# A change to a kernel

A Trainium2 kernel in raw Bass. Each change is traced through the code before it is run; then its result is given, and at the end why.

## The inputs

From the reference program:

~~~python
kernel_name = 'mk_adaln_ffn_d1_seqx_r4_c89a0a'
_drawn_inputs = setup_inputs
def setup_inputs(seed: int=0):
    np.random.seed(seed)
    _w = jnp.asarray
    def _rec_inputs():
        import jax
        import jax.numpy as jnp
        _rk = jax.random.key(seed)
        x = 7.22e-05 + 1 * jax.random.normal(jax.random.fold_in(_rk, 1), (16, 256, 512), jnp.float32)
        _lenS = 256 - jax.random.randint(jax.random.fold_in(_rk, 7), (16,), 0, max(1, 256 // 4) + 1, jnp.int32)
        _lenS2 = 256 - jax.random.randint(jax.random.fold_in(_rk, 8), (16,), 0, max(1, 256 // 4) + 1, jnp.int32)
        cond_2048 = jax.random.bernoulli(jax.random.fold_in(_rk, 11), 0.5063, (16, 512)).astype(jnp.float32)
        return (x, cond_2048)
    x, cond_2048 = _rec_inputs()
    def _L0_cond_setup():
        import jax, jax.numpy as jnp
        import numpy as np
        NH = 8
        NEG = -1e+30
        key = jax.random.key(seed)
        k1, k2, k3, k4 = jax.random.split(key, 4)
        B, D, T = (4, 256, 512)
        x = jax.random.normal(k1, (B, D, T), dtype=jnp.float32)
        mask = jax.random.randint(k2, (B, T), 0, 2).astype(jnp.float32)
        lim = float(np.sqrt(6.0 / (D + D)))
        Wq = jax.random.uniform(k3, (D, D), dtype=jnp.float32, minval=-lim, maxval=lim)
        Wo = jax.random.uniform(k4, (D, D), dtype=jnp.float32, minval=-lim, maxval=lim)
        return {'x': x, 'mask': mask, 'Wq': Wq, 'Wo': Wo}
    _L0_cond_all = _L0_cond_setup()
    _L0_cond_in = {k: v for k, v in _L0_cond_all.items() if k in ('Wq', 'Wo')}
    del _L0_cond_all
    def _L0_ffn_setup():
        import jax, jax.numpy as jnp
        import numpy as np
        B, S, D, I, E, K = (4, 256, 512, 256, 8, 2)
        key = jax.random.key(seed)
        ks = jax.random.split(key, 7)
        def w(k, shape, fan_in):
            return jax.random.normal(k, shape, dtype=jnp.float32) * fan_in ** (-0.5)
        return {'hidden_states': jax.random.normal(ks[0], (B, S, D), dtype=jnp.float32), 'router_w': w(ks[1], (D, E), D), 'gate_up_w': w(ks[2], (E, D, 2 * I), D), 'down_w': w(ks[3], (E, I, D), I), 'shared_gate_w': w(ks[4], (D, I), D), 'shared_up_w': w(ks[5], (D, I), D), 'shared_down_w': w(ks[6], (I, D), I)}
    _L0_ffn_all = _L0_ffn_setup()
    _L0_ffn_in = {k: v for k, v in _L0_ffn_all.items() if k in ('router_w', 'gate_up_w', 'down_w', 'shared_gate_w', 'shared_up_w', 'shared_down_w')}
    del _L0_ffn_all
    return {'x': x, 'cond_2048': cond_2048, 'L0_cond_Wq': _L0_cond_in['Wq'], 'L0_cond_Wo': _L0_cond_in['Wo'], 'L0_ffn_router_w': _L0_ffn_in['router_w'], 'L0_ffn_gate_up_w': _L0_ffn_in['gate_up_w'], 'L0_ffn_down_w': _L0_ffn_in['down_w'], 'L0_ffn_shared_gate_w': _L0_ffn_in['shared_gate_w'], 'L0_ffn_shared_up_w': _L0_ffn_in['shared_up_w'], 'L0_ffn_shared_down_w': _L0_ffn_in['shared_down_w']}
def setup_inputs(seed=0):
    import zlib
    import numpy as np
    out = dict(_drawn_inputs(seed))
    spreads = {}
    factors = {}
    for name, (base, spread) in spreads.items():
        noise = np.random.default_rng([zlib.crc32(name.encode()), seed]).standard_normal(out[name].shape)
        drawn = base * np.exp(spread * noise) if base else spread * noise
        out[name] = jnp.asarray(drawn.astype(out[name].dtype))
    for name, factor in factors.items():
        out[name] = (out[name] * factor).astype(out[name].dtype)
    return out
~~~

## The kernel

This version passes the check below. Parts that the changes do not touch are left out, as marked.

~~~python
from contextlib import ExitStack
import numpy as np
import concourse.bass as bass
from concourse import mybir
ALU = mybir.AluOpType
ACT = mybir.ActivationFunctionType
AX = mybir.AxisListType
F32 = mybir.dt.float32
F32R = mybir.dt.float32r
I32 = mybir.dt.int32
P = 128
BANK = 512
DK = 32
NEG = -1e30
LOWEST = -3.0e38
FIRST, MIDDLE, LAST = range(3)
MISC = [("k1_0", 0, 0), ("q1_0", 1, 1), ("k1_1", 2, 0), ("prev_ctx1_1", 3, 1), ("q1_1", 4, 0), ("max0_1", 4, 1), ("next_q0", 5, 0),
        ("prev_normed1", 6, 1), ("prev_hid0", 6, 0), ("prev_hid1", 7, 1), ("k1_2", 9, 1),
        ("q1_2", 10, 0), ("prev_hidT0", 10, 1), ("ctx0_0", 11, 0), ("k1_3", 12, 1), ("max1_0", 12, 0),
        ("q1_3", 13, 1), ("prev_hidT1", 14, 0),
        ("k0_0", 16, 0), ("q0_0", 17, 1), ("k0_1", 18, 0), ("ctx0_1", 19, 1), ("q0_1", 20, 0), ("max1_1", 20, 1),
        ("normed0", 22, 1), ("prev_router", 22, 0), ("next_q1", 23, 0), ("k0_2", 25, 1), ("q0_2", 26, 0),
        ("ctx1_0", 27, 0), ("k0_3", 28, 1), ("next_max0_0", 28, 0), ("q0_3", 29, 1)]
MISC_SETUP = [("wqT", 0), ("woT", 1), ("maskT", 0), ("q0", 0)]     + [(f"s0{c}_{h}", i) for h in range(4) for i, c in enumerate("kq")] + [("q1", 0), ("max0", 1)]
MISC_TAIL = [("tail_ctx1", 0), ("tail_normed", 1), ("tail_hid0", 0), ("tail_hid1", 1), ("tail_hidT0", 1),
             ("tail_hidT1", 0), ("tail_router", 1)]
BANK_OF = dict([(m[0], m[-1]) for m in MISC + MISC_SETUP + MISC_TAIL])
def misc_list(kind):
    return [m for m in MISC
            if not (kind == FIRST and m[0].startswith("prev"))
            and not (kind == LAST and (m[0].startswith("next") or m[0][:2] in ("k0", "q0")))]
def in_bank(uses, name):
    return [m[0] for m in uses if m[-1] == BANK_OF[name]]
def misc_count(b, kind, name):
    before = len(in_bank(MISC_SETUP, name))
    if kind != FIRST:
        before = before + len(in_bank(misc_list(FIRST), name)) + len(in_bank(misc_list(MIDDLE), name)) * (b - 1)
    return before + in_bank(misc_list(kind), name).index(name)
def setup_count(name):
    return in_bank(MISC_SETUP, name).index(name)
def tail_count(rows, name):
    return len(in_bank(MISC_SETUP, name)) + len(in_bank(misc_list(FIRST), name)) + len(in_bank(misc_list(LAST), name)) \
        + len(in_bank(misc_list(MIDDLE), name)) * (rows - 2) + in_bank(MISC_TAIL, name).index(name)
def fp32r(value):
    return float((np.float32(value).view(np.uint32) & np.uint32(0xFFFFF000)).view(np.float32))
def build(nc, x, cond, wq, wo, router_w, gate_up_w, down_w, sh_gate_w, sh_up_w, sh_down_w, out, stop_after=9):
    B, D, T = x.shape
    E, _, F2 = gate_up_w.shape
    I = F2 // 2
    KD = D // P
    KT = T // P
    NQ = T // P
    G = D // P
    TOKENS = B * D
    TT = TOKENS // P
    SCALE = float(DK) ** -0.5
    assert T == BANK and KD == G == 2
    ctx = ExitStack()
    with ctx:
        def sb(name, shape, dt=F32):
            return ctx.enter_context(nc.sbuf_tensor(name, shape, dt))
        def sem(name):
            return ctx.enter_context(nc.semaphore(name))
        bank = [ctx.enter_context(nc.psum_tensor(f"bank{i}", [P, BANK], F32)) for i in range(8)]
        hidden = nc.dram_tensor("hidden_dram", [TOKENS, T], F32)
# ... lines 66 to 72 left out
        def sb(name, shape, dt=F32):
            return attention.enter_context(nc.sbuf_tensor(name, shape, dt))
        HPU = 4
        NJ = HPU * NQ
        BIAS_ROWS = 5
        MASK_ONE = 2.0 ** 50
        MASK_NEG = fp32r(NEG / SCALE / BIAS_ROWS / MASK_ONE)
        R_MASK, R_MAX = 3 * DK, 3 * DK + BIAS_ROWS
        K_MAX, K_ALL = R_MAX, R_MAX + 2
# ... lines 82 to 96 left out
        vals = [sb(f"vals{g}", [P, NQ, HPU, 2 * DK]) for g in range(G)]
        row_max = [sb(f"row_max{g}", [P, NJ]) for g in range(G)]
        max_hi = sb("max_hi", [2 * NQ, P], F32R)
        max_lo = sb("max_lo", [2 * NQ, P], F32R)
# ... lines 101 to 113 left out
        ident_ready = sem("ident_ready")
        ones_ready = sem("ones_ready")
        written = [sem(f"misc_written{i}") for i in range(2)]
        emptied = [sem(f"misc_emptied{i}") for i in range(2)]
        vals_ready = sem("vals_ready")
        cols_cleared = sem("cols_cleared")
        mask_copied = sem("mask_copied")
        cols_ready = sem("cols_ready")
        qm_ready = sem("qm_ready")
        hi_ready = sem("hi_ready")
        logits_written = sem("logits_written")
        logits_reduced = sem("logits_reduced")
        max_hi_ready = sem("max_hi_ready")
        keys_written = sem("keys_written")
        probs_ready = sem("probs_ready")
        weighed = sem("weighed")
        ctx_copied = sem("ctx_copied")
        inv_ready = sem("inv_ready")
        hidden_stored = sem("hidden_stored")
        pool_waits_passed = sem("pool_waits_passed")
        sp_waits_passed = sem("sp_waits_passed")
        block = attention.enter_context(nc.Block())
        def rows(eng, body):
            body(0, FIRST)
            with eng.Fori(1, B - 1) as b:
                body(b, MIDDLE)
            body(B - 1, LAST)
        def is_int(n, m):
            return isinstance(n, int) and n == m
        def tail(name):
            return tail_count(B, name)
        def four(m):
            return m[:, :].rearrange("p (k c) -> p k c", c=P)
        @block.sync
        def _(sp):
            def load_max(b, g, two, name, count):
                i = BANK_OF[name]
                sp.wait_ge(emptied[i], count + 1)
                for i, part in enumerate((max_hi, max_lo)):
                    dst = q_stack[g][R_MAX + i:R_MAX + i + 1, 2 * two:2 * two + 2, :]
                    sp.dma_start(dst.bitcast(F32).rearrange("o h (q p) -> o (h q) p", p=P), part[:, :].bitcast(F32))\
                        .then_inc(max_loaded[g], 16)
            def store_hidden(b, copied):
                for i in range(2):
                    sp.wait_ge(emptied[i], copied[i])
                    sp.sem_inc(sp_waits_passed, 1)
                sp.dma_start(hidden[bass.ds(b * D, D), :].rearrange("(k p) t -> p k t", p=P), hid[:, :, :])\
                    .then_inc(hidden_stored, 16)
            sp.sem_inc(hidden_stored, 16)
            sp.dma_start(w_nat[:, 0, :, :], wq.rearrange("(m p) d -> p m d", p=P)).then_inc(weights_loaded[0], 16)
            sp.dma_start(x_row[:, :, :], x[0].rearrange("(k p) t -> p k t", p=P)).then_inc(x_loaded, 16)
            sp.dma_start(mask_nat[:, :], cond.rearrange("b (q p) -> (b q) p", p=P)).then_inc(mask_loaded, 16)
            sp.dma_start(w_nat[:, 1, :, :], wo.rearrange("(m p) d -> p m d", p=P)).then_inc(weights_loaded[1], 16)
            sp.dma_start(router_sb[:, :, :], router_w.rearrange("(k p) e -> p k e", p=P)).then_inc(router_loaded, 16)
            load_max(0, 0, 0, "max0", setup_count("max0"))
            for dst, src in zip(shared_in, (sh_gate_w, sh_up_w)):
                sp.dma_start(dst[:, :, :], src.rearrange("(k p) i -> p k i", p=P)).then_inc(shared_loaded, 16)
            sp.dma_start(shared_out[:, :, :], sh_down_w.rearrange("(k p) d -> p k d", p=P)).then_inc(shared_loaded, 16)
            def body(b, kind):
                if kind != LAST:
                    sp.wait_ge(qm_ready, 2 * b + 2)
                    sp.sem_inc(sp_waits_passed, 1)
                    sp.dma_start(x_row[:, :, :], x[bass.ds(b + 1, 1)].rearrange("o (k p) t -> p (o k) t", p=P))\
                        .then_inc(x_loaded, 16)
                load_max(b, 0, 1, "max0_1", misc_count(b, kind, "max0_1"))
                if kind != FIRST:
                    store_hidden(b - 1, [misc_count(b, kind, f"prev_hid{i}") + 1 for i in range(2)])
                load_max(b, 1, 0, "max1_0", misc_count(b, kind, "max1_0"))
                load_max(b, 1, 1, "max1_1", misc_count(b, kind, "max1_1"))
                if kind != LAST:
                    load_max(b + 1, 0, 0, "next_max0_0", misc_count(b, kind, "next_max0_0"))
            rows(sp, body)
            store_hidden(B - 1, [tail(f"tail_hid{i}") + 1 for i in range(2)])
            sp.wait_ge(hidden_stored, 16 * B + 16)
        @block.gpsimd
        def _(pool):
            nc.gpsimd.memset(ident[:, :], 0.0).then_inc(ident_cleared, 1)
            pool.wait_ge(ident_cleared, 1)
            nc.gpsimd.affine_select(out=ident[:, :], in_=ident[:, :], compare_op=ALU.not_equal, fill=1.0,
                                    base=0, pattern=[[-1, P]], channel_multiplier=1).then_inc(ident_ready, 1)
            def split(b, g, name, copied):
                u = 2 * b + g
                if not is_int(u, 0):
                    pool.wait_ge(cols_ready, 4 * u)
                    pool.sem_inc(pool_waits_passed, 1)
                nc.gpsimd.tensor_copy(mask_now[:, :], mask_cols[:, bass.ds(b * NQ, NQ)]).then_inc(mask_copied, 1)
                pool.wait_ge(mask_copied, u + 1)
                pool.wait_ge(emptied[BANK_OF[name]], copied)
                nc.gpsimd.tensor_tensor(qm[:, :, :], q_nat[:, :, :],
                                        mask_now[:, :].unsqueeze(2).broadcast_to([P, NQ, P]), ALU.mult)\
                    .then_inc(qm_ready, 1)
                m = mask_now[:, :].unsqueeze(2).unsqueeze(3).broadcast_to([P, NQ, HPU, BIAS_ROWS])
                nc.gpsimd.tensor_scalar(q_cols[g][:, :, :, R_MASK:R_MAX], m, MASK_ONE, None, ALU.mult)\
                    .then_inc(cols_ready, 1)
                nc.gpsimd.tensor_scalar(k_cols[g][:, :, :, R_MASK:R_MAX], m, -MASK_NEG, MASK_NEG, ALU.mult, ALU.add)\
                    .then_inc(cols_ready, 1)
                pool.wait_ge(hi_ready, 4 * u + 4)
                whole = qm[:, :, :].rearrange("p k (h d) -> p k h d", h=HPU)
                for cols, at in ((q_cols[g], DK), (k_cols[g], 2 * DK)):
                    nc.gpsimd.tensor_tensor(cols[:, :, :, at:at + DK], whole, q_cols[g][:, :, :, 0:DK], ALU.subtract)\
                        .then_inc(cols_ready, 1)
            def values(u, g, steps_before):
                if steps_before is not None:
                    pool.wait_ge(weighed, steps_before)
                    pool.sem_inc(pool_waits_passed, 1)
                nc.gpsimd.tensor_copy(vals[g][:, :, :, 0:DK], q_nat[:, :, :].rearrange("p k (h d) -> p k h d", h=HPU))\
                    .then_inc(vals_ready, 1)
            pool.wait_ge(cols_cleared, 4)
            pool.wait_ge(emptied[BANK_OF["maskT"]], setup_count("maskT") + 1)
            split(0, 0, "q0", setup_count("q0") + 1)
            values(0, 0, None)
            split(0, 1, "q1", setup_count("q1") + 1)
            def body(b, kind):
                values(2 * b + 1, 1, None if kind == FIRST else 2 * NJ * b)
                if kind != LAST:
                    split(b + 1, 0, "next_q0", misc_count(b, kind, "next_q0") + 1)
                    values(2 * b + 2, 0, 2 * NJ * b + NJ)
                    split(b + 1, 1, "next_q1", misc_count(b, kind, "next_q1") + 1)
            rows(pool, body)
        @block.tensor
        def _(pe):
            def turn(dst, src, n=P):
                return nc.tensor.transpose(dst, src, ident[0:n, 0:n])
# ... lines 237 to 257 left out
            def turn_normed(m, name, count):
                pe.wait_ge(emptied[BANK_OF[name]], count)
                return turn_blocks(m, lambda k: ctx_nat[:, k, :, :].rearrange("p h d -> p (h d)"), NQ)
            def hidden_half(m, e, copied):
                pe.wait_ge(emptied[BANK_OF["prev_normed1"]], copied)
                for g in range(G):
                    last = nc.tensor.matmul(m[:, :], woT[:, g, e * P:(e + 1) * P], ctxn[:, g, :],
                                            start=(g == 0), stop=(g == G - 1))
                return last
            def turn_hidden(m, e, copied):
                pe.wait_ge(emptied[BANK_OF[f"prev_hid{e}"]], copied)
                return turn_blocks(m, lambda k: hid[:, e, k * P:(k + 1) * P], KT)
            def route(m, copied):
                for e in range(KD):
                    pe.wait_ge(emptied[BANK_OF[f"prev_hidT{e}"]], copied[e])
                    for k in range(KT):
                        last = nc.tensor.matmul(m[:, e * E:(e + 1) * E], hidT[:, e, k, :], router_sb[:, k, :],
                                                start=(k == 0), stop=(k == KT - 1))
                return last
            def use(name, count, f, *args):
                i = BANK_OF[name]
                if not is_int(count, 0):
                    pe.wait_ge(emptied[i], count)
                f(misc[i], *args).then_inc(written[i], 1)
            def use_misc(b, kind, slot):
                for name, s, _ in misc_list(kind):
                    if s != slot:
                        continue
                    c = misc_count(b, kind, name)
                    u = 2 * b
                    done = lambda n: misc_count(b, kind, n) + 1
                    job = {
                        "prev_ctx1_1": (turn_ctx, u - 1, 1), "ctx0_0": (turn_ctx, u, 0),
                        "ctx0_1": (turn_ctx, u, 1), "ctx1_0": (turn_ctx, u + 1, 0),
                        "max0_1": (turn_max, u, 0, 1), "max1_0": (turn_max, u + 1, 1, 0),
                        "max1_1": (turn_max, u + 1, 1, 1), "next_max0_0": (turn_max, u + 2, 0, 0),
                        "prev_normed1": (turn_normed, "prev_ctx1_1", "prev_ctx1_1"), "normed0": (turn_normed, "ctx0_1", "ctx0_1"),
                        "next_q0": (project_q, b + 1, 0), "next_q1": (project_q, b + 1, 1)}
                    if name[1] in "01" and name[0] in "qk":
                        h, g = int(name[-1]), int(name[1])
                        j = (turn_cols, u + 1 if g else u + 2, (q_cols if name[0] == "q" else k_cols)[g], h)
                    elif name.startswith("prev_hid") or name == "prev_router":
                        if name == "prev_router":
                            j = (route, [done("prev_hidT0"), done("prev_hidT1")])
                        elif "T" in name:
                            j = (turn_hidden, int(name[-1]), done(f"prev_hid{name[-1]}"))
                        else:
                            j = (hidden_half, int(name[-1]), done("prev_normed1"))
                    else:
                        j = job[name]
                        if j[0] is turn_normed:
                            j = (turn_normed, j[1], done(j[2]))
                    use(name, c, *j)
            def find_logits(u, g, two, i):
                n = 4 * NQ * u + 2 * NQ * two + i
                h, q = 2 * two + i // NQ, i % NQ
                if not (isinstance(n, int) and n < 2):
                    pe.wait_ge(logits_reduced, n - 1)
                nc.tensor.matmul(logit_bank[i % 2][:, :], q_stack[g][0:K_MAX, h, q * P:(q + 1) * P],
                                 k_stack[g][0:K_MAX, h, :], start=True, stop=True).then_inc(logits_written, 1)
            def stack_ready(name, count):
                pe.wait_ge(emptied[BANK_OF[name]], count + 1)
            def head_and_block(j):
                two, k, h = j // (2 * NQ), (j // 2) % NQ, j % 2
                return two, k, 2 * two + h, h
            def find_keys(b, g, j):
                n = NJ * (2 * b + g) + j
                two, k, h, _ = head_and_block(j)
                if j == 2:
                    pe.wait_ge(vals_ready, 2 * b + g + 1)
                if j % (2 * NQ) == 0:
                    pe.wait_ge(max_loaded[g], 64 * b + 32 * (two + 1))
                if not (isinstance(n, int) and n < 2):
                    pe.wait_ge(probs_ready, n - 1)
                nc.tensor.matmul(key_bank[j % 2][:, :], k_stack[g][0:K_ALL, h, k * P:(k + 1) * P],
                                 q_stack[g][0:K_ALL, h, :], start=True, stop=True).then_inc(keys_written, 1)
            def weigh(u, g, j):
                n = NJ * u + j
                two, k, h, half = head_and_block(j)
                pe.wait_ge(probs_ready, n + 1)
                if k == 0 and half == 0:
                    if not (isinstance(u, int) and 2 * u + two < 2):
                        pe.wait_ge(ctx_copied, 2 * u + two - 1)
                nc.tensor.matmul(ctx_bank[two][half * 64:half * 64 + 64, :], vals[g][:, k, h, :],
                                 probsT[j % 4][:, :], start=(k == 0), stop=(k == NQ - 1)).then_inc(weighed, 1)
            pe.wait_ge(ident_ready, 1)
            for i, name in enumerate(("wqT", "woT")):
                pe.wait_ge(weights_loaded[i], 16)
                last = None
                for k in range(KD):
                    for m in range(KD):
                        c = k * D + m * P
                        last = turn(misc[BANK_OF[name]][:, c:c + P], w_nat[:, i, m, k * P:(k + 1) * P])
                last.then_inc(written[BANK_OF[name]], 1)
            pe.wait_ge(mask_loaded, 16)
            use("maskT", setup_count("maskT"), lambda m: turn(m[:, 0:B * NQ], mask_nat[:, :], B * NQ))
            pe.wait_ge(emptied[BANK_OF["wqT"]], 1)
            use("q0", setup_count("q0"), project_q, 0, 0)
            for name, _ in MISC_SETUP:
                if name.startswith("s0"):
                    use(name, setup_count(name), turn_cols, 0, (q_cols if name[2] == "q" else k_cols)[0], int(name[-1]))
                if name == "q1":
                    use(name, setup_count(name), project_q, 0, 1)
            for name, _ in MISC_SETUP:
                if name.startswith("s0"):
                    stack_ready(name, setup_count(name))
            for i in range(2 * NQ):
                find_logits(0, 0, 0, i)
            use("max0", setup_count("max0"), turn_max, 0, 0, 0)
            pe.wait_ge(router_loaded, 16)
            pe.wait_ge(ones_ready, G)
            pe.wait_ge(emptied[BANK_OF["woT"]], setup_count("woT") + 1)
            def body(b, kind):
                for s in range(2 * NJ):
                    g, j = divmod(s, NJ)
                    u = 2 * b + g
                    last_unit = kind == LAST and g == 1
                    if j in (0, 2) and (kind != FIRST or g == 1):
                        h = 2 + j // 2
                        if g == 1:
                            for c in "kq":
                                stack_ready(f"{c}1_{h}", misc_count(b, kind, f"{c}1_{h}"))
                    if j in (8, 10) and not last_unit:
                        h = (j - 8) // 2
                        for c in "kq":
                            name = f"{c}1_{h}" if g == 0 else f"{c}0_{h}"
                            stack_ready(name, misc_count(b, kind, name))
                    def logits(i):
                        if j % 8 < NQ:
                            if j < 8:
                                find_logits(u, g, 1, 2 * j + i)
                            elif not last_unit:
                                find_logits(u + 1, 1 - g, 0, 2 * (j - 8) + i)
                    logits(0)
                    find_keys(b, g, j)
                    logits(1)
                    if kind != FIRST or s >= 2:
                        if j >= 2:
                            weigh(u, g, j - 2)
                        else:
                            weigh(u - 1, 1 - g, j - 2 + NJ)
                    use_misc(b, kind, s)
            rows(pe, body)
            u = 2 * B - 1
            for j in (NJ - 2, NJ - 1):
                weigh(u, 1, j)
            use("tail_ctx1", tail("tail_ctx1"), turn_ctx, u, 1)
            use("tail_normed", tail("tail_normed"), turn_normed, "tail_ctx1", tail("tail_ctx1") + 1)
            for e in range(2):
                use(f"tail_hid{e}", tail(f"tail_hid{e}"), hidden_half, e, tail("tail_normed") + 1)
            for e in range(2):
                use(f"tail_hidT{e}", tail(f"tail_hidT{e}"), turn_hidden, e, tail(f"tail_hid{e}") + 1)
            use("tail_router", tail("tail_router"), route, [tail(f"tail_hidT{e}") + 1 for e in range(2)])
        @block.scalar
        def _(act):
            def empty(name, count, dst, view=lambda m: m[:, :]):
                i = BANK_OF[name]
                act.wait_ge(written[i], count + 1)
                nc.scalar.activation(dst, view(misc[i]), ACT.Copy).then_inc(emptied[i], 1)
            def empty_q(name, count, u):
                if not is_int(u, 0):
                    act.wait_ge(qm_ready, u)
                    act.wait_ge(vals_ready, u)
                empty(name, count, q_nat[:, :, :], four)
            def upper(u, g):
                act.wait_ge(qm_ready, u + 1)
                whole = qm[:, :, :].rearrange("p k (h d) -> p k h d", h=HPU)
                for cols, at in ((q_cols[g], 0), (q_cols[g], 2 * DK), (k_cols[g], 0), (k_cols[g], DK)):
                    nc.scalar.activation(cols[:, :, :, at:at + DK].bitcast(F32R), whole, ACT.Copy)\
                        .then_inc(hi_ready, 1)
            def empty_stack(name, count, stack, h):
                empty(name, count, stack[:, h, :])
            def upper_max(name, count, n):
                i = BANK_OF[name]
                act.wait_ge(written[i], count + 1)
                if not is_int(n, 0):
# ... lines 434 to 439 left out
            def exp(n, j):
                act.wait_ge(keys_written, n + 1)
                if not (isinstance(n, int) and n < 4):
                    act.wait_ge(weighed, n - 3)
                nc.scalar.activation(probsT[j % 4][:, :], key_bank[j % 2][:, :], ACT.Exp, scale=SCALE)\
                    .then_inc(probs_ready, 1)
            def copy_ctx(u, two):
                act.wait_ge(weighed, NJ * u + 2 * NQ * (two + 1))
                nc.scalar.activation(ctx_raw[two][:, :], ctx_bank[two][:, :], ACT.Copy).then_inc(ctx_copied, 1)
            def empty_misc(b, kind, slot):
                for name, s, _ in misc_list(kind):
                    if s != slot:
                        continue
                    c = misc_count(b, kind, name)
                    if name in ("next_q0", "next_q1"):
                        empty_q(name, c, 2 * b + 2 + int(name[-1]))
                    elif name[0] == "k":
                        empty_stack(name, c, k_stack[int(name[1])], int(name[-1]))
                    elif name == "prev_normed1":
                        empty(name, c, ctxn[:, 1, :])
                    elif name == "normed0":
                        empty(name, c, ctxn[:, 0, :])
                    elif name == "prev_hid0":
                        act.wait_ge(hidden_stored, 16 * b)
                        empty(name, c, hid[:, 0, :])
                    elif name == "prev_hidT0":
                        empty(name, c, hidT[:, 0, :, :], four)
                    elif name == "max0_1":
                        upper_max(name, c, (b, 0, 0))
                    elif name == "max1_0":
                        upper_max(name, c, (b, 0, 1))
                    elif name == "max1_1":
                        upper_max(name, c, (b, 1, 0))
                    elif name == "next_max0_0":
                        upper_max(name, c, (b, 1, 1))
            empty("wqT", 0, wqT[:, :, :], lambda m: m[:, :].rearrange("p (k c) -> p k c", k=KD))
# ... lines 476 to 485 left out
            def body(b, kind):
                for s in range(2 * NJ):
                    g, j = divmod(s, NJ)
                    exp(NJ * (2 * b + g) + j, j)
                    if j == 1 and (kind != FIRST or g == 1):
                        copy_ctx(2 * b + g - 1, 1)
                    if j == 2 * NQ + 1:
                        copy_ctx(2 * b + g, 0)
                    empty_misc(b, kind, s)
                    if j == 7 and kind != LAST:
                        upper(2 * b + 2 + g, g)
            rows(act, body)
            copy_ctx(2 * B - 1, 1)
            empty("tail_normed", tail("tail_normed"), ctxn[:, 1, :])
            act.wait_ge(hidden_stored, 16 * B)
            empty("tail_hid0", tail("tail_hid0"), hid[:, 0, :])
            empty("tail_hidT0", tail("tail_hidT0"), hidT[:, 0, :, :], four)
        @block.vector
        def _(dve):
            def empty(name, count, dst, view=lambda m: m[:, :]):
                i = BANK_OF[name]
                dve.wait_ge(written[i], count + 1)
                nc.vector.tensor_copy(dst, view(misc[i])).then_inc(emptied[i], 1)
            def reduce(u, g, two, i):
                dve.wait_ge(logits_written, 4 * NQ * u + 2 * NQ * two + i + 1)
                c = 2 * NQ * two + i
                nc.vector.tensor_reduce(row_max[g][:, c:c + 1], logit_bank[i % 2][:, :], AX.X, ALU.max)\
                    .then_inc(logits_reduced, 1)
            def lower_max(name, count, n):
                i = BANK_OF[name]
                dve.wait_ge(max_hi_ready, n + 1)
                nc.vector.scalar_tensor_tensor(out=max_lo[:, :], in0=misc[i][0:2 * NQ, 0:P], scalar=-1.0,
                                               in1=max_hi[:, :].bitcast(F32), op0=ALU.mult, op1=ALU.subtract)\
                    .then_inc(emptied[i], 1)
            def normalise(name, count, u, two):
                i = BANK_OF[name]
                n = 2 * u + two
                v = misc[i][:, :].rearrange("p (k h c) -> p k h c", k=NQ, h=2)
                dve.wait_ge(written[i], count + 1)
                nc.vector.reciprocal(inv_sum[two][:, :, :], v[:, :, :, DK]).then_inc(inv_ready, 1)
                dve.wait_ge(inv_ready, n + 1)
                nc.vector.tensor_tensor(ctx_nat[:, :, 2 * two:2 * two + 2, :], v[:, :, :, 0:DK],
                                        inv_sum[two][:, :, :].unsqueeze(3).broadcast_to([P, NQ, 2, DK]), ALU.mult)\
                    .then_inc(emptied[i], 1)
            def empty_misc(b, kind, slot):
                for name, s, _ in misc_list(kind):
                    if s != slot:
                        continue
                    c = misc_count(b, kind, name)
                    if name[0] == "q":
                        empty(name, c, q_stack[int(name[1])][:, int(name[-1]), :])
                    elif name == "prev_hid1":
                        dve.wait_ge(hidden_stored, 16 * b)
                        empty(name, c, hid[:, 1, :])
                    elif name == "prev_hidT1":
                        empty(name, c, hidT[:, 1, :, :], four)
                    elif name == "prev_router":
                        empty(name, c, logits_all[:, bass.ds((b - 1) * KD, KD), :],
                              lambda m: m[:, 0:KD * E].rearrange("p (k e) -> p k e", k=KD))
                    elif name == "max0_1":
                        lower_max(name, c, 4 * b + 1)
                    elif name == "max1_0":
                        lower_max(name, c, 4 * b + 2)
                    elif name == "max1_1":
                        lower_max(name, c, 4 * b + 3)
                    elif name == "next_max0_0":
                        lower_max(name, c, 4 * b + 4)
                    elif name == "prev_ctx1_1":
                        normalise(name, c, 2 * b - 1, 1)
                    elif name == "ctx0_0":
                        normalise(name, c, 2 * b, 0)
                    elif name == "ctx0_1":
                        normalise(name, c, 2 * b, 1)
                    elif name == "ctx1_0":
                        normalise(name, c, 2 * b + 1, 0)
            for g in range(G):
                nc.vector.memset(k_cols[g][:, :, :, R_MAX:P], 1.0).then_inc(cols_cleared, 1)
                nc.vector.memset(q_cols[g][:, :, :, R_MAX:P], 0.0).then_inc(cols_cleared, 1)
                nc.vector.memset(vals[g][:, :, :, DK:2 * DK], 1.0).then_inc(ones_ready, 1)
            for name, _ in MISC_SETUP:
                if name.startswith("s0q"):
                    empty(name, setup_count(name), q_stack[0][:, int(name[-1]), :])
            for i in range(2 * NQ):
                reduce(0, 0, 0, i)
            lower_max("max0", setup_count("max0"), 0)
            def body(b, kind):
                for s in range(2 * NJ):
                    g, j = divmod(s, NJ)
                    u = 2 * b + g
                    for i in range(2):
                        if j < NQ:
                            reduce(u, g, 1, 2 * j + i)
                        if 8 <= j < 8 + NQ and not (kind == LAST and g == 1):
                            reduce(u + 1, 1 - g, 0, 2 * (j - 8) + i)
                    empty_misc(b, kind, s)
            rows(dve, body)
            normalise("tail_ctx1", tail("tail_ctx1"), 2 * B - 1, 1)
            dve.wait_ge(hidden_stored, 16 * B)
            empty("tail_hid1", tail("tail_hid1"), hid[:, 1, :])
            empty("tail_hidT1", tail("tail_hidT1"), hidT[:, 1, :, :], four)
            empty("tail_router", tail("tail_router"), logits_all[:, (B - 1) * KD:B * KD, :],
                  lambda m: m[:, 0:KD * E].rearrange("p (k e) -> p k e", k=KD))
        attention.close()
        NT = -(-(2 * TOKENS + E * (P - 1)) // (2 * P)) * 2
        KI = I // P
        def sb(name, shape, dt=F32):
            return ctx.enter_context(nc.sbuf_tensor(name, shape, dt))
        gate_up_sb = sb("gate_up_sb", [P, E * KT, F2])
        down_sb = sb("down_sb", [P, E * KI, T])
        experts_loaded = sem("experts_loaded")
        slot_token = sb("slot_token", [P, NT], I32)
        slot_prob = sb("slot_prob", [P, NT])
        tile_expert = sb("tile_expert", [1, NT], I32)
        token_slot = sb("token_slot", [P, 2, TT], I32)
        expert_rows = nc.dram_tensor("expert_rows_dram", [NT * P, T], F32)
        routing = ExitStack()
        ctx.enter_context(routing)
        with routing:
            def rb(name, shape, dt=F32):
                return routing.enter_context(nc.sbuf_tensor(name, shape, dt))
            AT_ONCE = 4
            expert_no = rb("expert_no", [P, TT, E])
            before_e = rb("before_e", [P, E, E])
            tile_no = rb("tile_no", [P, NT])
            place_no = rb("place_no", [P, P])
            token_no = rb("token_no", [P, TT])
            place_i = rb("place_i", [P, P], I32)
# ... lines 613 to 640 left out
            def rsem(name):
                return routing.enter_context(nc.semaphore(name))
# ... lines 643 to 652 left out
            def _(sp):
                for e in range(E):
                    sp.dma_start(gate_up_sb[:, e * KT:(e + 1) * KT, :],
                                 gate_up_w[e].rearrange("(k p) f -> p k f", p=P)).then_inc(experts_loaded, 16)
                    sp.dma_start(down_sb[:, e * KI:(e + 1) * KI, :],
                                 down_w[e].rearrange("(k p) d -> p k d", p=P)).then_inc(experts_loaded, 16)
            @block2.gpsimd
            def _(pool):
                kw = dict(allow_small_or_imprecise_dtypes=True)
                nc.gpsimd.iota(expert_no[:, :, :], [[0, TT], [1, E]], base=0, channel_multiplier=0, **kw)
                nc.gpsimd.iota(tile_no[:, :], [[1, NT]], base=0, channel_multiplier=0, **kw)
                nc.gpsimd.iota(place_no[:, :], [[1, P]], base=0, channel_multiplier=0, **kw)
                nc.gpsimd.iota(token_no[:, :], [[P, TT]], base=0, channel_multiplier=1, **kw)
                nc.gpsimd.memset(ones[:, :], 1.0).then_inc(constants_ready, 1)
                nc.gpsimd.memset(before_e[:, :, :], 1.0).then_inc(constants_ready, 1)
                pool.wait_ge(constants_ready, 2)
                nc.gpsimd.affine_select(out=earlier[:, :], in_=ones[:, :], compare_op=ALU.is_gt, fill=0.0,
                                        base=0, pattern=[[1, P]], channel_multiplier=-1)
                nc.gpsimd.affine_select(out=before_e[:, :, :], in_=before_e[:, :, :], compare_op=ALU.is_gt, fill=0.0,
                                        base=0, pattern=[[1, E], [-1, E]], channel_multiplier=0)\
                    .then_inc(constants_ready, 1)
            @block2.scalar
            def _(act):
                act.wait_ge(best_ready, 1)
                nc.scalar.activation(sigm[:, :, :], best[:, :, :], ACT.Exp, scale=-1.0).then_inc(sigm_ready, 1)
            @block2.tensor
            def _(pe):
                pe.wait_ge(constants_ready, 3)
                pe.wait_ge(both_ready, 1)
                flat = both[:, :, :].rearrange("p t e -> p (t e)")
                nc.tensor.matmul(bank[0][:, 0:TT * E], earlier[:, :], flat, start=True, stop=True)
                nc.tensor.matmul(bank[1][:, 0:TT * E], ones[:, :], flat, start=True, stop=True).then_inc(counted, 1)
                for n in range(2 * TT):
                    pe.wait_ge(pair_ready, n + 1)
                    nc.tensor.matmul(bank[2][:, 0:2 * NT], at_place[n % AT_ONCE][:, :],
                                     at_tile[n % AT_ONCE][:, :, :].rearrange("p a b -> p (a b)"),
                                     start=(n == 0), stop=(n == 2 * TT - 1)).then_inc(pair_added, 1)
            @block2.vector
            def _(dve):
# ... lines 692 to 715 left out
                dve.wait_ge(sigm_ready, 1)
                link(v.tensor_scalar(sigm[:, :, :], sigm[:, :, :], 1.0, None, ALU.add))
                link(v.reciprocal(prob[:, :, :], sigm[:, :, :]))
                dve.wait_ge(counted, 1)
# ... lines 720 to 727 left out
                link(v.tensor_tensor(slots[:, :, :], spare[:, :, :],
                                     bank[0][:, 0:TT * E].rearrange("p (t e) -> p t e", e=E), ALU.add))
                link(v.tensor_scalar(rest[:, 0, :], inclusive[:, TT - 1, :], 1.0 / P, None, ALU.mult))
                link(v.tensor_tensor(over[:, :, :], rest[:, 0, :].unsqueeze(2).broadcast_to([P, E, TT]),
                                     tile_no[:, 0:TT].unsqueeze(1).broadcast_to([P, E, TT]), ALU.is_gt))
# ... lines 733 to 748 left out
                link(v.tensor_copy(slot_i[:, :, :], slot_f[:, :, :]))
                v.tensor_scalar(s_tile_i[:, :, :], slot_i[:, :, :], P.bit_length() - 1, None, ALU.logical_shift_right)
                link(v.tensor_scalar(s_place_i[:, :, :], slot_i[:, :, :], P - 1, None, ALU.bitwise_and))
                v.tensor_copy(s_tile[:, :, :], s_tile_i[:, :, :])
                link(v.tensor_copy(s_place[:, :, :], s_place_i[:, :, :]))
                for n in range(2 * TT):
                    c, t = divmod(n, TT)
                    if n >= AT_ONCE:
                        dve.wait_ge(pair_added, n - AT_ONCE + 1)
                    v.tensor_scalar(at_place[n % AT_ONCE][:, :], place_no[:, :], s_place[:, c, t:t + 1], None, ALU.is_equal)
                    v.tensor_scalar(at_tile[n % AT_ONCE][:, 0, :], tile_no[:, :], s_tile[:, c, t:t + 1],
                                    token_no[:, t:t + 1], ALU.is_equal, ALU.mult)
# ... lines 761 to 767 left out
        with experts:
            def eb(name, shape, dt=F32):
                return [experts.enter_context(nc.sbuf_tensor(f"{name}{i}", shape, dt)) for i in range(2)]
            def esem(name):
                return experts.enter_context(nc.semaphore(name))
# ... lines 773 to 804 left out
            def first(n):
                return isinstance(n, int) and n < 2
            def exists(n):
                return not isinstance(n, int) or 0 <= n < NT
            @block3.gpsimd
            def _(pool):
                def step(n, i):
                    if not exists(n):
                        return
                    if not first(n):
                        pool.wait_ge(scaled, n - 1)
                    nc.gpsimd.tensor_copy(row_prob[i][:, :], slot_prob[:, bass.ds(n, 1)])
                    nc.gpsimd.tensor_copy(row_no[i][:, :], slot_token[:, bass.ds(n, 1)]).then_inc(row_no_ready, 1)
                    pool.wait_ge(row_no_ready, n + 1)
                    pool.sem_inc(pool_waits_passed, 1)
                    nc.gpsimd.indirect_dma_start(rows_in[i][:, :], None, hidden[:, :],
                                                 bass.IndirectOffsetOnAxis(ap=row_no[i][:, 0:1], axis=0))\
                        .then_inc(gathered[i], 16)
                tiles(pool, step)
            @block3.vector
            def _(dve):
                def scale_rows(n, i):
                    dve.wait_ge(gathered[i], 8 * (n - i) + 16)
                    if not first(n):
                        dve.wait_ge(in_turned, n - 1)
                    nc.vector.tensor_scalar(rows_scaled[i][:, :], rows_in[i][:, :], row_prob[i][:, 0:1], None, ALU.mult)\
                        .then_inc(scaled, 1)
                def combine(n, i):
                    dve.wait_ge(silu_done, n + 1)
                    if not first(n):
                        dve.wait_ge(h_turned, n - 1)
                    nc.vector.tensor_tensor(act_h[i][:, :], gated[i][:, :], gu_bank[i][:, I:F2], ALU.mult)\
                        .then_inc(h_done, 1)
                def copy_h(n, i):
                    dve.wait_ge(h_turned, n + 1)
                    if not first(n):
                        dve.wait_ge(down_done, n - 1)
                    nc.vector.tensor_copy(act_hT[i][:, :, :],
                                          hT_bank[i][:, 0:I].rearrange("p (k c) -> p k c", k=KI)).then_inc(h_copied, 1)
                def step(n, i):
                    if exists(n - 1):
                        copy_h(n - 1, 1 - i)
                    if exists(n):
                        combine(n, i)
                    if exists(n + 2):
                        scale_rows(n + 2, i)
                for n in range(2):
                    scale_rows(n, n)
                tiles(dve, step)
            @block3.scalar
            def _(act):
                def copy_in(n, i):
                    act.wait_ge(in_turned, n + 1)
                    if not first(n):
                        act.wait_ge(gu_done, n - 1)
                    nc.scalar.activation(rows_T[i][:, :, :], inT_bank[i][:, :].rearrange("p (k c) -> p k c", k=KT),
                                         ACT.Copy).then_inc(in_copied, 1)
                def silu(n, i):
                    act.wait_ge(gu_done, n + 1)
                    if not first(n):
                        act.wait_ge(h_done, n - 1)
                    nc.scalar.activation(gated[i][:, :], gu_bank[i][:, 0:I], ACT.Silu).then_inc(silu_done, 1)
                def copy_out(n, i):
                    act.wait_ge(down_done, n + 1)
                    if not first(n):
                        act.wait_ge(stored[i], 8 * (n - i))
                    nc.scalar.activation(rows_out[i][:, :], out_bank[i][:, :], ACT.Copy).then_inc(out_copied, 1)
                def step(n, i):
                    if exists(n):
                        silu(n, i)
                    if exists(n + 1):
                        copy_in(n + 1, 1 - i)
                    if exists(n - 1):
                        copy_out(n - 1, 1 - i)
                copy_in(0, 0)
                tiles(act, step)
            @block3.sync
            def _(sp):
                def step(n, i):
                    if exists(n - 1):
                        sp.wait_ge(out_copied, n)
                        sp.sem_inc(sp_waits_passed, 1)
                        sp.dma_start(expert_rows[bass.ds((n - 1) * P, P), :], rows_out[1 - i][:, :])\
                            .then_inc(stored[1 - i], 16)
                tiles(sp, step)
                for i in range(2):
                    sp.wait_ge(stored[i], 8 * NT)
# ... lines 892 to 894 left out
                def expert(n):
                    return pe.value_load(tile_expert[0:1, bass.ds(n, 1)], min_val=0, max_val=E - 1)
# ... lines 897 to 944 left out
        with shared:
            def fb(name, shape, dt=F32):
                return [shared.enter_context(nc.sbuf_tensor(f"{name}{i}", shape, dt)) for i in range(2)]
            def fsem(name):
                return shared.enter_context(nc.semaphore(name))
# ... lines 950 to 981 left out
            def first_rows(b, n=2):
                return isinstance(b, int) and b < n
            def is_row(b):
                return not isinstance(b, int) or 0 <= b < B
            out_rows = out.rearrange("b d t -> (b d) t")
            @block4.sync
            def _(sp):
                def load(b, i):
                    if not first_rows(b):
                        sp.wait_ge(tok_turned, 2 * (b - 1))
                        sp.sem_inc(sp_waits_passed, 1)
                    sp.dma_start(tok[i][:, :, :], hidden[bass.ds(b * D, D), :].rearrange("(k p) t -> p k t", p=P))\
                        .then_inc(tok_loaded[i], 16)
                def load_x(b, i):
                    if not first_rows(b):
                        sp.wait_ge(x_added, 2 * (b - 1))
                        sp.sem_inc(sp_waits_passed, 1)
                    sp.dma_start(x_in[i][:, :, :], x[bass.ds(b, 1)].rearrange("o (k p) t -> p (o k) t", p=P))\
                        .then_inc(x_in_loaded[i], 16)
                def step(b, i):
                    if is_row(b):
                        load_x(b, i)
                    if is_row(b + 2):
                        load(b + 2, i)
                load(0, 0)
                load(1, 1)
                row_steps(sp, step)
# ... lines 1009 to 1083 left out
            def _(pool):
                def step(b, i):
                    if not is_row(b):
                        return
                    for h in range(KD):
                        n = 2 * b + h
                        if not first_rows(b, 1):
                            pool.wait_ge(total_ready, n - 1)
                        for c in range(2):
                            nc.gpsimd.tensor_copy(slot_no[c][h][:, :], token_slot[:, c, bass.ds(n, 1)])\
                                .then_inc(slot_no_ready, 1)
                        pool.wait_ge(slot_no_ready, 2 * n + 2)
                        pool.sem_inc(pool_waits_passed, 1)
                        for c in range(2):
                            nc.gpsimd.indirect_dma_start(expert_row[c][h][:, :], None, expert_rows[:, :],
                                                         bass.IndirectOffsetOnAxis(ap=slot_no[c][h][:, 0:1], axis=0))\
                                .then_inc(row_gathered[h], 16)
                row_steps(pool, step)
# ... lines 1102 to 1134 left out
_INS = ["x", "cond_2048", "L0_cond_Wq", "L0_cond_Wo", "L0_ffn_router_w", "L0_ffn_gate_up_w", "L0_ffn_down_w",
        "L0_ffn_shared_gate_w", "L0_ffn_shared_up_w", "L0_ffn_shared_down_w"]
def kernel(**inputs):
# ... lines 1138 to 1142 left out
    for name in _INS:
        a = np.ascontiguousarray(inputs[name])
        arrays[f"in_{name}"] = a
        args.append(nc.dram_tensor(f"in_{name}", a.shape, mybir.dt.from_np(a.dtype), kind="ExternalInput").ap())
    shape = inputs["x"].shape
    args.append(nc.dram_tensor("out_0", shape, F32, kind="ExternalOutput").ap())
# ... lines 1149 to 1152 left out
~~~

## The check

Each version is built for the chip and then run in the instruction-level simulator with its race detector on. The run must end, and the outputs must be finite and agree with the reference within bounds. A version can fail by a data race, a semaphore race, a deadlock, NaN or inf, wrong values, a read of memory that it has not written, or a refusal by the build. The simulator fills memory that was never written with NaN and refuses most reads of bytes that still belong to an earlier tile. The race detector takes semaphore waits and drains, with what follows from them, as order. Queue order serves between TensorE's matmuls and transposes, except in the row-tile case below; on another engine it does not order a compute instruction's write after an earlier compute instruction's read, whatever the distance. It also counts as data races, when nothing orders them, two engines on one PSUM bank and 32-partition quadrant, reads included; two matmuls from different row tiles of one tiling mode into one bank and quadrant; and two Pool instructions in which different Q7 cores both read or both write the same 16 partitions, the cores being counted from each operand's start partition. A wait on an engine's compute instruction covers its earlier compute instructions. Most reads of SBUF or PSUM bytes last written under another tensor's name are refused, padding included.

## Change 1, to the kernel above

~~~diff
--- before.py
+++ after.py
@@ -14,13 +14,13 @@
 NEG = -1e30
 LOWEST = -3.0e38
 FIRST, MIDDLE, LAST = range(3)
-MISC = [("k1_0", 0, 0), ("q1_0", 1, 1), ("k1_1", 2, 0), ("prev_ctx1_1", 3, 1), ("q1_1", 4, 0), ("max0_1", 4, 1), ("next_q0", 5, 0),
-        ("prev_normed1", 6, 1), ("prev_hid0", 6, 0), ("prev_hid1", 7, 1), ("k1_2", 9, 1),
-        ("q1_2", 10, 0), ("prev_hidT0", 10, 1), ("ctx0_0", 11, 0), ("k1_3", 12, 1), ("max1_0", 12, 0),
-        ("q1_3", 13, 1), ("prev_hidT1", 14, 0),
-        ("k0_0", 16, 0), ("q0_0", 17, 1), ("k0_1", 18, 0), ("ctx0_1", 19, 1), ("q0_1", 20, 0), ("max1_1", 20, 1),
-        ("normed0", 22, 1), ("prev_router", 22, 0), ("next_q1", 23, 0), ("k0_2", 25, 1), ("q0_2", 26, 0),
-        ("ctx1_0", 27, 0), ("k0_3", 28, 1), ("next_max0_0", 28, 0), ("q0_3", 29, 1)]
+MISC = [("k1_0", 0, 0), ("q1_0", 1, 1), ("k1_1", 2, 0), ("max0_1", 3, 1), ("q1_1", 4, 0), ("prev_ctx1_1", 4, 1),
+        ("next_q0", 5, 0), ("prev_normed1", 6, 1), ("prev_hid0", 7, 0), ("prev_hid1", 8, 1), ("k1_2", 9, 0),
+        ("q1_2", 10, 1), ("prev_hidT0", 10, 0), ("max1_0", 11, 1), ("k1_3", 12, 0), ("ctx0_0", 12, 1),
+        ("q1_3", 13, 0), ("prev_hidT1", 14, 1),
+        ("k0_0", 16, 0), ("q0_0", 17, 1), ("k0_1", 18, 0), ("max1_1", 19, 1), ("q0_1", 20, 0), ("ctx0_1", 20, 1),
+        ("prev_router", 22, 0), ("normed0", 22, 1), ("next_q1", 23, 0), ("k0_2", 25, 1), ("q0_2", 26, 0),
+        ("next_max0_0", 27, 1), ("k0_3", 28, 0), ("ctx1_0", 28, 1), ("q0_3", 29, 0)]
 MISC_SETUP = [("wqT", 0), ("woT", 1), ("maskT", 0), ("q0", 0)]     + [(f"s0{c}_{h}", i) for h in range(4) for i, c in enumerate("kq")] + [("q1", 0), ("max0", 1)]
 MISC_TAIL = [("tail_ctx1", 0), ("tail_normed", 1), ("tail_hid0", 0), ("tail_hid1", 1), ("tail_hidT0", 1),
              ("tail_hidT1", 0), ("tail_router", 1)]
@@ -144,6 +144,14 @@
             return tail_count(B, name)
         def four(m):
             return m[:, :].rearrange("p (k c) -> p k c", c=P)
+        def logits_at(j):
+            if j < 3:
+                return 0, 1, 2 * j + 2
+            if 7 <= j < 11:
+                return 1, 0, 2 * (j - 7)
+            if j == NJ - 1:
+                return 1, 1, 0
+            return None
         @block.sync
         def _(sp):
             def load_max(b, g, two, name, count):
@@ -364,6 +372,8 @@
             for i in range(2 * NQ):
                 find_logits(0, 0, 0, i)
             use("max0", setup_count("max0"), turn_max, 0, 0, 0)
+            for i in range(2):
+                find_logits(0, 0, 1, i)
             pe.wait_ge(router_loaded, 16)
             pe.wait_ge(ones_ready, G)
             pe.wait_ge(emptied[BANK_OF["woT"]], setup_count("woT") + 1)
@@ -372,31 +382,24 @@
                     g, j = divmod(s, NJ)
                     u = 2 * b + g
                     last_unit = kind == LAST and g == 1
-                    if j in (0, 2) and (kind != FIRST or g == 1):
-                        h = 2 + j // 2
-                        if g == 1:
-                            for c in "kq":
-                                stack_ready(f"{c}1_{h}", misc_count(b, kind, f"{c}1_{h}"))
-                    if j in (8, 10) and not last_unit:
-                        h = (j - 8) // 2
-                        for c in "kq":
-                            name = f"{c}1_{h}" if g == 0 else f"{c}0_{h}"
+                    if j in (7, NJ - 1) and not last_unit:
+                        stacks = [f"{c}{1 - g}_{h}" for h in ((0, 1) if j == 7 else (2, 3)) for c in "kq"]
+                        for name in {BANK_OF[m]: m for m in stacks}.values():
                             stack_ready(name, misc_count(b, kind, name))
                     def logits(i):
-                        if j % 8 < NQ:
-                            if j < 8:
-                                find_logits(u, g, 1, 2 * j + i)
-                            elif not last_unit:
-                                find_logits(u + 1, 1 - g, 0, 2 * (j - 8) + i)
+                        found = logits_at(j)
+                        if found and not (last_unit and found[0]):
+                            du, two, n = found
+                            find_logits(u + du, g ^ du, two, n + i)
                     logits(0)
                     find_keys(b, g, j)
                     logits(1)
+                    use_misc(b, kind, s)
                     if kind != FIRST or s >= 2:
                         if j >= 2:
                             weigh(u, g, j - 2)
                         else:
                             weigh(u - 1, 1 - g, j - 2 + NJ)
-                    use_misc(b, kind, s)
             rows(pe, body)
             u = 2 * B - 1
             for j in (NJ - 2, NJ - 1):
@@ -568,15 +571,16 @@
             for i in range(2 * NQ):
                 reduce(0, 0, 0, i)
             lower_max("max0", setup_count("max0"), 0)
+            for i in range(2):
+                reduce(0, 0, 1, i)
             def body(b, kind):
                 for s in range(2 * NJ):
                     g, j = divmod(s, NJ)
                     u = 2 * b + g
-                    for i in range(2):
-                        if j < NQ:
-                            reduce(u, g, 1, 2 * j + i)
-                        if 8 <= j < 8 + NQ and not (kind == LAST and g == 1):
-                            reduce(u + 1, 1 - g, 0, 2 * (j - 8) + i)
+                    found = logits_at(j)
+                    if found and not (kind == LAST and g == 1 and found[0]):
+                        for i in range(2):
+                            reduce(u + found[0], g ^ found[0], found[1], found[2] + i)
                     empty_misc(b, kind, s)
             rows(dve, body)
             normalise("tail_ctx1", tail("tail_ctx1"), 2 * B - 1, 1)
~~~

### Trace

1. Hunks in order.
   - `MISC`: new slots and banks. All `max*`/`ctx*` entries move to bank 1. `prev_hidT0` goes from bank 1 to 0 and `prev_hidT1` from 0 to 1. `prev_hid0`/`prev_hid1` move one slot later. `BANK_OF`, `misc_count` and `tail_count` follow. `MISC_SETUP` and `MISC_TAIL` are unchanged.
   - `logits_at(j)`: new helper, three windows per unit.
   - PE setup: two more `find_logits(0, 0, 1, i)`, on the logit banks and `logits_written`.
   - PE body: `stack_ready` now at j = 7 and 15, one wait per bank; logits follow `logits_at`; `use_misc` comes before `weigh`.
   - DVE: matching two setup reduces, and body reduces through `logits_at`.

2. Logit order. With n = 16u + 8·two + i, slots j = 0, 1, 2 give two=1, i = 2..7. Slots j = 7..10 give the next unit's two=0, i = 0..7. Slot j = 15 gives the next unit's two=1, i = 0, 1. Setup supplies n = 8 and 9 for unit 0, so slot 0 continues at n = 10. PE and DVE use the same helper and the same `last_unit` exclusion, so n is consecutive on both. `pe.wait_ge(logits_reduced, n - 1)` keeps two banks alternating: n = 8 waits for 7, meaning n = 6 has left the even bank. The order holds.

3. Do the early logits read finished stacks? At j = 7, g = 0, the names are k1_0 (bank 0), q1_0 (1), k1_1 (0), q1_1 (0). The dict keeps the last per bank, q1_1 and q1_0, which have the highest counts there. At j = 15, g = 0, it keeps q1_3 (0) and q1_2 (1). For g = 1 it keeps q0_1 and q0_0, then k0_2 (1) and q0_3 (0). All were issued at earlier slots (4, 13, 20, 29 at the latest). Setup logits follow the `stack_ready` loop over every `s0` name. The removed g = 1 waits at j = 0 and 2 are subsumed by the wait at j = 15 of the previous unit. Closed.

4. Are maxima turned after their logits? `max0_1` at slot 3 follows logits ending at slot 2. `max1_0` at 11 follows those ending at 10. `max1_1` at 19 follows 18, and `next_max0_0` at 27 follows 26. The needs at slots 8, 16, 24 and the next 0 (`max_loaded`) come later. The order of maxima is unchanged, so the numbers n in `lower_max` still fit. The bodies of `turn_max` and `upper_max` are partly left out; nothing printed conflicts.

5. Does `use_misc` before `weigh` make a cycle? `prev_ctx1_1` at slot 4 needs `copy_ctx` at ACT slot 1, which needs the weigh issued at PE slot 1. `ctx0_0` at 12 needs the copy at slot 9, which needs the weigh of j = 7 issued at slot 9. `ctx0_1` at 20 and `ctx1_0` at 28 have the same margins. The misc jobs at slots 0 and 1 wait only on bank drains from earlier slots and on columns. No cycle appears from the printed lines.

6. Buffers reused by moved jobs. `prev_normed1` (slot 6) reads `ctx_nat` before `ctx0_0` (slot 12) rewrites it, and the DVE write waits on `written[1]` from a later PE instruction. `normed0` (22) precedes `ctx1_0` (28). `hid` is rewritten at slots 7 and 8 behind `hidden_stored, 16 * b`. These are ordered.

7. Dependency waits that use one entry's bank and another entry's count. In rows, `done(n)` counts in the bank of the same `prev_` name, so it is consistent. The tail reuses the same helpers with `tail_` counts, so the tail banks must equal the `prev_` banks:
   - `hidden_half` uses `BANK_OF["prev_normed1"]` = 1; `tail_normed` is 1. Equal.
   - `turn_hidden` uses `prev_hid0` = 0 and `prev_hid1` = 1; the tail has 0 and 1. Equal.
   - `turn_normed` uses the passed name `tail_ctx1`. Equal.
   - `route` does `pe.wait_ge(emptied[BANK_OF[f"prev_hidT{e}"]], copied[e])`. The new banks are 0 and 1, but `("tail_hidT0", 1)` and `("tail_hidT1", 0)`. Crossed. Before the change they were 1 and 0, equal.

8. Does the crossed wait bite? Counts with B = 16.
   - Setup: bank 0 has wqT, maskT, q0, four s0k, q1 = 8. Bank 1 has woT, four s0q, max0 = 6.
   - Middle row: 17 in bank 0, 16 in bank 1 (33 in all).
   - First row, without `prev`: bank 0 loses prev_hid0, prev_hidT0, prev_router, leaving 14. Bank 1 loses four, leaving 12.
   - Last row: bank 0 loses next_q0, next_q1, k0_0, k0_1, k0_3, q0_1, q0_2, q0_3, leaving 9. Bank 1 loses q0_0, k0_2, next_max0_0, leaving 13.
   - Before the tail: bank 0 has 8 + 14 + 14·17 + 9 = 269; bank 1 has 6 + 12 + 14·16 + 13 = 255.
   - Tail bank 0: tail_ctx1 269, tail_hid0 270, tail_hidT1 271. Tail bank 1: tail_normed 255, tail_hid1 256, tail_hidT0 257, tail_router 258.

9. Follow `use("tail_router", 258, route, [258, 272])`. The outer wait `emptied[1] >= 258` is met once tail_hidT0 is drained. For e = 0 the wait is `emptied[0] >= 258`, already true at 269; the outer wait covers ACT's write of `hidT[:, 0]`, so this part does not race. For e = 1 the wait is `emptied[1] >= 272`. Every bank 1 drain before the router sums to 258, and the only one left is the router's own, to 259, which needs `written[1]` from this very `route`. The value 272 is unreachable, so PE stops for ever and DVE stops at `empty("tail_router")`.

10. Weighing: the schedule, logit, stack and buffer checks close for the rows, and no earlier race emerged in the printed lines. The tail stall is certain on every schedule, because `MISC_TAIL` kept the old banks for `hidT` while `route` looks up the new ones. The forecast is a hang at the tail router.

Verdict before the run: it deadlocks (chance of passing: 3 in 100).

### Result

The version deadlocked.

~~~text
DeadlockException: Deadlock detected!
simulate(): machine quiescent with 22 timeline(s) still parked — deadlock:
  Core 0: PE waits for DVE, DVE waits for PE.
  The program has branches, so an instruction said to be still to come may never run.
  Core 0: PE is stuck at I-1786 (Matmult, kernel.py:282): misc_emptied1 (Sem114) is 258 and must be >= 272. DVE I-2916 (TensorCopy, kernel.py:511) would add 1, but DVE is stuck at it.
  Core 0: DVE is stuck at I-2916 (TensorCopy, kernel.py:511): misc_written1 (Sem112) is 258 and must be >= 259. PE I-1789 (Matmult, kernel.py:282) would add 1, but comes 3 instructions after I-1786, where PE is stuck.
  Core 0: ACT is stuck at I-2923 (EventSemaphore, just before kernel.py:681): barrier_Pool_Activation_PE_DVE_SP_release (Sem97) is 0 and must be >= 1. PL I-2932 (EventSemaphore, just before kernel.py:666) would add 4, but comes 1 instruction after I-2931, where PL is stuck; 3 more instructions would add t
~~~

## Trying a fix

Steps 7 to 9 found it: PE's `misc_emptied1` 258 against 272 is `route`'s crossed wait; DVE's 258 against 259 is the router drain behind it. ACT's line, cut off, only follows. Swapping the two `tail_hidT` banks supplies matching counts and keeps the new `MISC`.

~~~diff
--- before.py
+++ after.py
@@ -23,6 +23,6 @@
         ("next_max0_0", 27, 1), ("k0_3", 28, 0), ("ctx1_0", 28, 1), ("q0_3", 29, 0)]
 MISC_SETUP = [("wqT", 0), ("woT", 1), ("maskT", 0), ("q0", 0)]     + [(f"s0{c}_{h}", i) for h in range(4) for i, c in enumerate("kq")] + [("q1", 0), ("max0", 1)]
-MISC_TAIL = [("tail_ctx1", 0), ("tail_normed", 1), ("tail_hid0", 0), ("tail_hid1", 1), ("tail_hidT0", 1),
-             ("tail_hidT1", 0), ("tail_router", 1)]
+MISC_TAIL = [("tail_ctx1", 0), ("tail_normed", 1), ("tail_hid0", 0), ("tail_hid1", 1), ("tail_hidT0", 0),
+             ("tail_hidT1", 1), ("tail_router", 1)]
 BANK_OF = dict([(m[0], m[-1]) for m in MISC + MISC_SETUP + MISC_TAIL])
 def misc_list(kind):
~~~

`tail_hidT0` becomes use 271 of bank 0 and `tail_hidT1` use 257 of bank 1. `route` then waits for 272 on `emptied[0]` and 258 on `emptied[1]`, both reached before the router. ACT and DVE look up their banks by name, so their drains follow. The other tail banks already match. What remains is a race that the hang hid, perhaps resting on left-out lines; a pass is likely. Chance of passing: 88 in 100.

The patched version passed the check.

The run confirms the two swapped entries in the simulator; the patched version was not run on a chip. The patch cures the fault, adds no wait and gives up no part of the change. The forecast's "The other tail banks already match" is too wide: `tail_ctx1` has bank 0 against 1 for `prev_ctx1_1`, and `tail_router` has bank 1 against 0 for `prev_router`; both are harmless because each is looked up under its own name. `hidden_half`, `turn_hidden` and `route` still tie tail banks to `prev_` names.

## Why change 1 failed

The rule comes from the code: a wait can end only if the increments already made and those still to come, leaving out any behind the blocked engine, can reach its value. Taking the semaphore and the count from the same bank secures this here; a crossed pair may ask for a value out of reach, as for e = 1, or for one reached too early, as for e = 0, where the outer wait covered it. Before the change equal `prev_hidT` and `tail_hidT` banks kept the two together. The Trainium skill's page on debugging hangs lists unsatisfiable waits as a cause, so a chip would hang too.

The trace in hindsight. The forecast before the run was right, and by the real cause. Step 7 decided it by comparing the bank of each `prev_` name used in a shared helper with that of its `tail_` counterpart; steps 8 and 9 gave the numbers, which hold when recounted. Step 1 is loose where it says that all `max` and `ctx` entries move to bank 1, since four of the eight stood there already. Step 7 is too wide where it says that the tail banks must equal the `prev_` banks: this binds only banks that a helper looks up under a `prev_` name, and `turn_normed`, marked equal, is safe although `tail_ctx1` and `prev_ctx1_1` differ. Step 4 rested partly on the left-out bodies of `turn_max` and `upper_max`, and step 5 on those of `turn_ctx` and `turn_cols`. The patched version keeps the rest of the change and passed, so the logit order, the stack waits and the earlier `use_misc` are settled for the simulator.

To carry over. When entries of a bank table are moved, check every helper that takes the bank from one name and the count from another, here `prev_` against `tail_`, and work out the last wait value against all increments that can be made before that wait ends.
